# A change to a kernel

A Trainium2 kernel in raw Bass. Each change is traced through the code before it is run; then its result is given, and at the end why.

## The inputs

From the reference program:

~~~python
kernel_name = 'mk_flamingo_gated_d1_seqx_r2_6e1307'
~~~

The reference program's inputs, by name, type and shape:

~~~text
x: float32 [4, 1024, 2048]
ctx_4096: float32 [4, 64, 2048]
g_xattn: float32 [1]
g_ffn: float32 [1]
L0_xattn_Wq: float32 [2048, 2048]
L0_xattn_bq: float32 [2048]
L0_xattn_Wk: float32 [2048, 2048]
L0_xattn_bk: float32 [2048]
L0_ffn_Wq: float32 [64, 2048]
L0_ffn_Wr: float32 [48, 64]
L0_ffn_aux_keys: float32 [512, 64]
L0_ffn_aux_values: float32 [512, 2048]
L0_ffn_Wvd: float32 [128, 2048]
L0_ffn_Wvu: float32 [2048, 128]
L0_ffn_Wu1: float32 [512, 2048]
L0_ffn_bu1: float32 [512]
L0_ffn_Wu2: float32 [1, 512]
L0_ffn_bu2: float32 [1]
L0_ffn_gate_w1: float32 []
L0_ffn_gate_bias: float32 []
L0_ffn_log_rel: float32 [512]
~~~

## The kernel

This version passes the check below. Parts that the changes do not touch are left out, as marked.

~~~python
from contextlib import ExitStack
import concourse.bass as bass
from concourse import mybir
P = 128
D = 2048
KC = D // P
BATCH, SEQ, NCTX = 4, 1024, 64
TILES = BATCH * SEQ // P
PAIRS = TILES // 2
CR = BATCH * NCTX
HU = 512
BOT, RDIM, NSLOT, VB, TOPK = 64, 48, 512, 128, 8
QN = 512
QUADS, LANES = 4, 32
WQ_RING = 3
GROUPS = KC // 4
# ... lines 17 to 34 left out
def f32(ap):
    return ap.bitcast(F32)
def past(engine, sem, n):
    if not (isinstance(n, int) and n <= 0):
        engine.wait_ge(sem, n)
# ... lines 40 to 44 left out
def at(t, i):
    return t[:, bass.ds(i, 1), :].rearrange("p o n -> p (o n)")
class Memory:
    def __init__(self, nc, ctx, tag):
        self.nc, self.ctx, self.tag = nc, ctx, tag
    def sb(self, name, shape, dt=F32):
        return self.ctx.enter_context(self.nc.sbuf_tensor(f"{self.tag}_{name}", shape, dt))
    def ps(self, name, shape=(P, QN), dt=F32):
        return self.ctx.enter_context(self.nc.psum_tensor(f"{self.tag}_{name}", list(shape), dt))
    def sem(self, name):
        return self.ctx.enter_context(self.nc.semaphore(f"{self.tag}_{name}"))
def transpose_group(pe, bank, src, g, ident, rows=P, spread=False):
    for k in range(4):
        c = 4 * g + k
# ... lines 59 to 64 stand in the diff
        rows, T, ctxT, KT = keep["rows"], keep["T"], keep["ctxT"], keep["KT"]
        ident, ones, bias = keep["ident"], keep["ones"], keep["bias_cols"]
        crow = [keep["cent"][:, r * KC // 2:(r + 1) * KC // 2, :].rearrange("p c n -> p (c n)").bitcast(F32)
                for r in range(2)]
        raw = m.sb("bias_rows", [2 * KC, P])
        stats = [m.sb(f"stats{r}", [P, 4, 6]) for r in range(2)]
        mv = [m.sb(f"mv{r}", [P, 2]) for r in range(2)]
        diag = [m.sb(f"diag{r}", [P, P]) for r in range(2)]
        kf = [m.sb(f"key_f32_{u}", [P, CR]) for u in range(2)]
# ... lines 74 to 82 stand in the diff
        rows_in = [m.sem(f"rows_in{u}") for u in range(2)]
        wq_summed, wq_mean = m.sem("wq_summed"), m.sem("wq_mean")
        turned, hi_done, lo_done = m.sem("turned"), m.sem("hi_done"), m.sem("lo_done")
# ... lines 86 to 108 stand in the diff
                    sp.wait_ge(turned, C + GROUPS * (2 * j + u - 1))
                    load(sp, 2 * j + u, u)
            load_wq(sp, io, keep, 0)
            for u in range(2):
                sp.wait_ge(turned, C + GROUPS * (KC + u - 1))
                load_wq(sp, io, keep, u + 1)
        @block.gpsimd
        def _(pool):
            pool.memset(ident[:], 0.0).then_inc(ident_zero, 1)
            pool.memset(ones[:], 1.0).then_inc(ident_done, 1)
            pool.wait_ge(ident_zero, 1)
            pool.affine_select(out=ident[:], in_=ident[:], compare_op=ALU.not_equal, fill=1.0, base=0,
# ... lines 121 to 143 stand in the diff
                    if not first:
                        pe.wait_ge(biased, n - 1)
                    for g in range(GROUPS):
                        pe.wait_ge(lo_done, C + GROUPS * n + g + 1)
                        for c in range(4 * g, 4 * g + 4):
                            ins = split_product(pe, kp[u][:, 0:CR], (T[u][0][:, c, :], T[u][1][:, c, :]),
# ... lines 150 to 167 stand in the diff
        def ctx_part(n, part):
            r, g = n // GROUPS, n % GROUPS
# ... lines 170 to 176 stand in the diff
                                   bank[g][:].rearrange("p (k n) -> p k n", k=4),
                                   ACT.Copy).then_inc(hi_done, 1)
            def key_parts(n, u):
# ... lines 180 to 189 stand in the diff
                        act.wait_ge(wq_mean, 1)
                        wq_high(act, keep, 0).then_inc(next_hi, 1)
            for n in range(C):
# ... lines 193 to 207 stand in the diff
                    dve.tensor_tensor(T[u][1][:, 4 * g:4 * g + 4, :],
                                      bank[g][:].rearrange("p (k n) -> p k n", k=4),
                                      f32(T[u][0][:, 4 * g:4 * g + 4, :]), ALU.subtract).then_inc(lo_done, 1)
            def key_parts(n, u):
                dve.wait_ge(product, n + 1)
                dve.tensor_scalar(kf[u][:], kp[u][:, 0:CR], bias[:, bass.ds(n, 1)], None,
                                  ALU.add).then_inc(biased, 1)
                dve.drain()
                dve.scalar_tensor_tensor(dot[:], kf[u][:], bias[:, bass.ds(KC + n, 1)], dot[:],
                                         ALU.mult, ALU.add).then_inc(dot_done, 1)
                dve.wait_ge(key_hi, n + 1)
                hi = f32(KT[0][:, bass.ds(n, 1), :]).rearrange("p o n -> p (o n)")
                dve.tensor_tensor(KT[1][:, bass.ds(n, 1), :].rearrange("p o n -> p (o n)"), kf[u][:], hi,
                                  ALU.subtract)
            def body(j, last=False):
# ... lines 223 to 228 stand in the diff
                        wq_negative_mean(dve, keep, 0).then_inc(wq_mean, 1)
# ... lines 230 to 242 stand in the diff
                dve.drain()
# ... lines 244 to 257 stand in the diff
                              ATT_SCALE, None, ALU.mult)
def wq_slot(n):
    return (2, 0, 1)[n % WQ_RING]
def load_wq(sp, io, keep, n):
    sp.dma_start(keep["rows"][wq_slot(n)][:], io["Wq"][n * P:(n + 1) * P, :]).then_inc(keep["wq_in"][n % WQ_RING], 16)
def wq_sum(act, keep, n):
    rows = keep["rows"][wq_slot(n)]
    act.wait_ge(keep["wq_in"][n % WQ_RING], 16 * (n // WQ_RING + 1))
    return act.activation(rows[:], rows[:], ACT.Copy, accum_out=keep["wq_sum"][:, n:n + 1])
def wq_negative_mean(dve, keep, n):
    return dve.tensor_scalar(keep["wq_nmean"][:, n:n + 1], keep["wq_sum"][:, n:n + 1], -1.0 / D, None, ALU.mult)
def wq_high(act, keep, n):
    return act.activation(keep["T"][n % 2][0][:].rearrange("p c x -> p (c x)"), keep["rows"][wq_slot(n)][:],
                          ACT.Identity, bias=keep["wq_nmean"][:, n:n + 1])
def wq_low(dve, keep, n):
    hi, lo = (t[:].rearrange("p c x -> p (c x)") for t in keep["T"][n % 2])
    return dve.scalar_tensor_tensor(lo, keep["rows"][wq_slot(n)][:], keep["wq_nmean"][:, n:n + 1], f32(hi),
                                    ALU.add, ALU.subtract)
def score_weights_block(nc, io, scr, keep):
    with ExitStack() as ctx:
        m = Memory(nc, ctx, "sw")
# ... lines 279 to 285 stand in the diff
        out_hi, out_lo = m.sem("out_hi"), m.sem("out_lo")
        block = ctx.enter_context(nc.Block())
        HALVES = [slice(h * KC // 2, (h + 1) * KC // 2) for h in range(2)]
        @block.sync
        def _(sp):
            load_ffn(sp, io, rows, keep["ffn_in"], 0)
            for n in range(WQ_RING, KC):
                if n > WQ_RING:
                    sp.wait_ge(lo_done, n - WQ_RING)
                load_wq(sp, io, keep, n)
            for n in range(1, FFN_RING):
                sp.wait_ge(lo_done, KC - FFN_RING + n)
                load_ffn(sp, io, rows, keep["ffn_in"], n)
            for k in range(KC // 4):
                sp.wait_ge(out_lo, 2 * k + 2)
                for part in range(2):
                    sp.dma_start(scr["mt"][part].rearrange("(c p) n -> p c n", p=P)[:, 4 * k:4 * k + 4, :],
                                 f32(out[part][:, 4 * k:4 * k + 4, :])).then_inc(keep["mt_out"], 16)
# ... lines 304 to 312 stand in the diff
                    pool.dma_start(scr["cent"][part].rearrange("(p c) n -> p c n", c=KC)[:, HALVES[h], :],
                                   f32(ctxT[part][:, HALVES[h], :])).then_inc(keep["cent_out"], 16)
        @block.scalar
        def _(act):
            def row_sum(n):
                wq_sum(act, keep, n).then_inc(row_summed, 1)
            def weights_hi(n):
                act.wait_ge(row_mean, n)
                if n > 1:
                    act.wait_ge(used, n - 1)
                wq_high(act, keep, n).then_inc(hi_done, 1)
            row_sum(1)
            for n in range(1, KC):
# ... lines 326 to 328 left out
                if n == 6:
                    act.wait_ge(summed, 1)
                if n in (6, 7):
                    act.activation(ctxT[0][:, HALVES[n - 6], :], cent[:, HALVES[n - 6], :],
                                   ACT.Copy).then_inc(cent_hi, 1)
            for b in range(KC // 2):
                act.wait_ge(product, b + 1)
                act.activation(out[0][:, 2 * b:2 * b + 2, :], bank[b][:].rearrange("p (c n) -> p c n", c=2),
                               ACT.Copy).then_inc(out_hi, 1)
        @block.vector
        def _(dve):
# ... lines 340 to 342 left out
            def weights_lo(n):
                dve.wait_ge(hi_done, n)
                wq_low(dve, keep, n).then_inc(lo_done, 1)
            row_mean_of(1)
            for n in range(1, KC):
# ... lines 348 to 350 left out
                if n in (6, 7):
                    dve.wait_ge(cent_hi, n - 5)
                    dve.tensor_tensor(ctxT[1][:, HALVES[n - 6], :], cent[:, HALVES[n - 6], :],
                                      f32(ctxT[0][:, HALVES[n - 6], :]), ALU.subtract).then_inc(cent_lo, 1)
            for b in range(KC // 2):
                dve.wait_ge(out_hi, b + 1)
                dve.tensor_tensor(out[1][:, 2 * b:2 * b + 2, :], bank[b][:].rearrange("p (c n) -> p c n", c=2),
                                  f32(out[0][:, 2 * b:2 * b + 2, :]), ALU.subtract).then_inc(out_lo, 1)
        @block.tensor
        def _(pe):
            def step(n, u, first=False, last=False):
                hi, lo = T[u]
                if not first:
                    pe.wait_ge(lo_done, n)
                for c in range(KC):
# ... lines 366 to 368 left out
                    if last and c % 2 == 1:
                        ins.then_inc(product, 1)
# ... lines 371 to 388 left out
def load_ffn(sp, io, rows, sems, n):
    (src, r), u = ffn_jobs(io)[n], ffn_buffer(n)
# ... lines 391 to 393 left out
    else:
        sp.dma_start(rows[u][0:r, :], src).then_inc(sems[u], 16)
def ffn_block(nc, io, scr, keep):
    with ExitStack() as ctx:
        m = Memory(nc, ctx, "fw")
        ident, W = keep["ident"], keep["weights"]
        rows = keep["rows"]
# ... lines 401 to 411 left out
        bank = [m.ps(f"bank{i}") for i in range(GROUPS)]
        ps_av, ps_small, ps_rk, ps_g = m.ps("av"), m.ps("small"), m.ps("rk"), m.ps("g")
        rows_in = keep["ffn_in"]
        small_in, late_in, wvu_stored = m.sem("small_in"), m.sem("late_in"), m.sem("wvu_stored")
        turned, hi_done, lo_done = m.sem("turned"), m.sem("hi_done"), m.sem("lo_done")
        product, av_out, av_turned, av_kept = m.sem("product"), m.sem("av_out"), m.sem("av_turned"), m.sem("av_kept")
        keys_turned, keys_out, wr_turned, wr_out = (m.sem("keys_turned"), m.sem("keys_out"),
                                                    m.sem("wr_turned"), m.sem("wr_out"))
        wr2_done, ak2_done = m.sem("wr2_done"), m.sem("ak2_done")
        rk_ready, rk_out, g_ready = m.sem("rk_ready"), m.sem("rk_out"), m.sem("g_ready")
        slot_f32, slot_hi = m.sem("slot_f32"), m.sem("slot_hi")
        rs1, rs2, q2s = keep["rs1"], keep["rs2"], keep["q2s"]
        row_sum, row_nmean = m.sb("row_sum", [P, 1]), m.sb("row_nmean", [P, 1])
        centred = m.sem("centred")
        block = ctx.enter_context(nc.Block())
# ... lines 427 to 432 left out
        jobs = [(r, dst) for (_, r), dst in zip(ffn_jobs(io), targets)]
        @block.sync
        def _(sp):
            sp.dma_start(wr[:], io["Wr"]).then_inc(small_in, 16)
            sp.dma_start(ak[:], io["aux_keys"].rearrange("(t p) b -> p t b", p=P)).then_inc(small_in, 16)
            for half in range(2):
                sp.dma_start(logr[BOT:BOT + 2, half * NSLOT:(half + 1) * NSLOT],
                             io["log_rel"].rearrange("(a n) -> a n", a=1).broadcast_to([2, NSLOT])
                             ).then_inc(small_in, 16)
            for n in range(FFN_RING, len(jobs)):
                sp.wait_ge(turned, GROUPS * (n - FFN_RING + 1))
                load_ffn(sp, io, rows, rows_in, n)
            for n in ("bu1", "wu2"):
                sp.dma_start(keep[n][:], io[n].rearrange("(a n) -> a n", a=1).broadcast_to([P, HU])
# ... lines 447 to 456 stand in the diff
            def turn_values(k):
                pe.wait_ge(av_out, k + 1)
                if k:
                    pe.wait_ge(av_kept, k)
                for t in range(2):
                    ins = pe.transpose(ps_rk[:, t * P:(t + 1) * P], avT[:, t * P:(t + 1) * P], ident[:])
                ins.then_inc(av_turned, 1)
            for n, (r, _) in enumerate(jobs):
                if n in CENTRED_JOBS:
                    pe.wait_ge(centred, CENTRED_JOBS.index(n) + 1)
                else:
                    pe.wait_ge(rows_in[ffn_buffer(n)], 16 * (n // FFN_RING + 1))
                for g in range(GROUPS):
                    if n:
                        pe.wait_ge(lo_done, GROUPS * (n - 1) + g + 1)
                    transpose_group(pe, bank[g], rows[ffn_buffer(n)], g, ident, r,
                                    n in CENTRED_JOBS).then_inc(turned, 1)
                if n in PRODUCTS:
                    pe.wait_ge(lo_done, GROUPS * n)
# ... lines 476 to 478 left out
                    ins.then_inc(product, 1)
                if n - 1 in PRODUCTS:
                    turn_values(PRODUCTS.index(n - 1))
                if n == 2:
                    pe.wait_ge(small_in, 16 * 4)
                    for t in range(4):
                        ins = pe.transpose(ps_small[0:BOT, t * P:(t + 1) * P], ak[:, t, :], ident[:])
                    ins.then_inc(keys_turned, 1)
                    pe.transpose(ps_g[0:BOT, 0:RDIM], wr[:], ident[0:RDIM, 0:RDIM]).then_inc(wr_turned, 1)
# ... lines 488 to 502 left out
        def _(act):
            def centre(n):
                own, r = rows[ffn_buffer(n)], jobs[n][0]
                act.wait_ge(rows_in[ffn_buffer(n)], 16 * (n // FFN_RING + 1))
                act.activation(own[0:r, :], own[0:r, :], ACT.Copy, accum_out=row_sum[0:r, :])
                act.drain()
                act.activation(row_nmean[0:r, :], row_sum[0:r, :], ACT.Copy, scale=-1.0 / D)
                act.drain()
                act.activation(own[0:r, :], own[0:r, :], ACT.Identity,
                               bias=row_nmean[0:r, 0:1]).then_inc(centred, 1)
            for n, (r, dst) in enumerate(jobs):
# ... lines 514 to 519 left out
                if n == 6:
                    act.wait_ge(product, 1)
                if n == 8:
                    act.wait_ge(product, 2)
                for g in range(GROUPS):
                    act.wait_ge(turned, GROUPS * n + g + 1)
                    act.activation(dst[0][:, 4 * g:4 * g + 4, :],
                                   bank[g][:, 0:4 * r].rearrange("p (k n) -> p k n", k=4),
                                   ACT.Copy).then_inc(hi_done, 1)
                if n == 2:
                    act.wait_ge(small_in, 16 * 4)
                    act.activation(wr2[:, 0:BOT], wr[:], ACT.Copy)
                    act.activation(wr2[:, BOT:2 * BOT], wr[:], ACT.Copy).then_inc(wr2_done, 1)
                    act.activation(ak2[:, :, 0:BOT], ak[:], ACT.Copy, scale=0.125)
                    act.activation(ak2[:, :, BOT:2 * BOT], ak[:], ACT.Copy, scale=0.125).then_inc(ak2_done, 1)
                if n == 7:
# ... lines 536 to 538 left out
                    act.activation(rs2[BOT:BOT + 2, :], logr[BOT:BOT + 2, :], ACT.Copy).then_inc(slot_hi, 1)
        @block.vector
        def _(dve):
            dve.memset(q2s[BOT:BOT + 2, :].bitcast(F32), 1.0)
            for n, (r, dst) in enumerate(jobs):
                if n == CENTRED_JOBS[0]:
                    dve.wait_ge(keep["mt_out"], MT_STORED)
                for g in range(GROUPS):
                    turned_group = bank[g][:, 0:4 * r].rearrange("p (k n) -> p k n", k=4)
                    if n == WVU:
                        dve.wait_ge(turned, GROUPS * n + g + 1)
                        dve.tensor_copy(wvuT[:, 4 * g:4 * g + 4, :], turned_group).then_inc(lo_done, 1)
                    else:
                        dve.wait_ge(hi_done, high_parts(n) + g + 1)
                        dve.tensor_tensor(dst[1][:, 4 * g:4 * g + 4, :], turned_group,
                                          f32(dst[0][:, 4 * g:4 * g + 4, :]), ALU.subtract).then_inc(lo_done, 1)
                if n in PRODUCTS:
                    dve.wait_ge(product, PRODUCTS.index(n) + 1)
# ... lines 557 to 575 left out
                if n == 7:
                    dve.wait_ge(slot_hi, 1)
                    dve.tensor_tensor(rs2[0:BOT, 0:NSLOT], gate2[0:BOT, :], f32(rs1[0:BOT, 0:NSLOT]), ALU.subtract)
                    dve.tensor_tensor(rs2[0:BOT, NSLOT:2 * NSLOT], akT8[0:BOT, :],
                                      f32(rs1[0:BOT, NSLOT:2 * NSLOT]), ALU.subtract)
                    dve.tensor_tensor(rs2[BOT:BOT + 1, :], logr[BOT:BOT + 1, :], f32(rs2[BOT:BOT + 1, :]),
                                      ALU.subtract)
            dve.wait_ge(late_in, 32)
            dve.tensor_scalar(keep["wu2"][:], keep["wu2"][:], 0.5, None, ALU.mult)
# ... lines 585 to 595 stand in the diff
def join_batch_b(sp, scr, done, part, k):
    sp.dma_start(scr["b"][part, :, :, :, k, :],
                 scr[("mt", "cent")[k]][part].rearrange("(p c) (b n) -> p c b n", c=KC, n=NCTX)).then_inc(done, 16)
def load_joined_b(sp, scr, keep, b):
    for part in range(2):
        sp.dma_start(f32(keep["bw"][part][:, :, 0:2 * NCTX]),
                     scr["b"][part, :, :, bass.ds(b, 1), :, :].rearrange("p c o k n -> p c (o k n)")
                     ).then_inc(keep["b_in"], 16)
def load_ctx(sp, scr, keep, b):
    for half in range(2):
        sp.dma_start(f32(keep["ctx_out"][1][half * NCTX:(half + 1) * NCTX, b % 2, :]),
                     scr["ctx"][b * NCTX:(b + 1) * NCTX, :]).then_inc(keep["ctx_in"][b % 2], 16)
def context_high(act, keep, done, b):
    hi, raw = keep["ctx_out"]
    act.wait_ge(keep["ctx_in"][b % 2], 32 * (b // 2 + 1))
    act.activation(hi[:, b % 2, :], f32(raw[:, b % 2, :]), ACT.Copy).then_inc(done, 1)
def context_low(engine, keep, high_done, done, b):
    hi, raw = keep["ctx_out"]
    engine.wait_ge(high_done, b + 1)
    engine.tensor_tensor(raw[:, b % 2, :], f32(raw[:, b % 2, :]), f32(hi[:, b % 2, :]),
                         ALU.subtract).then_inc(done, 1)
def load_batch_b(sp, scr, keep, b):
    for part in range(2):
        for k, name in enumerate(("mt", "cent")):
            sp.dma_start(f32(keep["bw"][part][:, :, k * NCTX:(k + 1) * NCTX]),
                         scr[name][part].rearrange("(p c) n -> p c n", c=KC)[:, :, bass.ds(b * NCTX, NCTX)]
                         ).then_inc(keep["b_in"], 16)
def token_block(nc, io, scr, keep):
    with ExitStack() as ctx:
        m = Memory(nc, ctx, "tk")
        ident = keep["ident"]
        bw, wu, rs1, rs2, av = keep["bw"], keep["wu"], keep["rs1"], keep["rs2"], keep["av"]
        blocks, plain = keep["blocks"], keep["plain"]
# ... lines 629 to 651 left out
        bank = [m.ps(f"bank{i}") for i in range(2)]
        psA, psB = m.ps("hidden_sum"), [m.ps(f"b_sum{u}") for u in range(2)]
        psR, psS, psM = m.ps("router"), m.ps("slots"), m.ps("small")
        cT, tgx = keep["ctxT"], keep["tgx"]
# ... lines 656 to 660 left out
        S = {n: m.sem(n) for n in (
            "cw_product", "cw_padded", "cw_scaled", "cw_high", "cw_low", "cw_stored", "cw_in", "joined", "turned", "x_hi",
            "x_lo", "b_sum", "c_sum",
            "row_sum", "mean", "squares", "rstd1", "neg_scores", "exp", "att", "att_turned", "att_hi", "att_lo",
# ... lines 665 to 669 left out
        mean, var, rstd, learned = (keep["stats"][:, :, k] for k in range(4))
        v = {n: hw[:, k * TILES:(k + 1) * TILES] for k, n in enumerate(names)}
        total, rowsum, half_bu2 = (hw[:, len(names) * TILES + k:len(names) * TILES + k + 1] for k in range(3))
        ps_total = psA
        b_in = keep["b_in"]
        block = ctx.enter_context(nc.Block())
        G = GROUPS
        def load_batch_cw(sp, b):
            for half in range(2):
                sp.dma_start(f32(cw1[half * NCTX:(half + 1) * NCTX, :]),
                             scr["cw"][0, bass.ds(b * NCTX, NCTX), :]).then_inc(S["cw_in"], 16)
# ... lines 681 to 687 stand in the diff
        def _(sp):
            sp.wait_ge(keep["mt_out"], MT_STORED)
            sp.wait_ge(keep["cent_out"], 16 * 4)
            load_batch_b(sp, scr, keep, 0)
            for r in range(2):
                sp.wait_ge(S["cw_low"], r + 1)
                for part, src in ((0, f32(cw_hi[r])), (1, cw_lo[r])):
                    sp.dma_start(scr["cw"][part, r * P:(r + 1) * P, :], src).then_inc(S["cw_stored"], 16)
# ... lines 696 to 698 left out
            for t in range(1, 8):
                load_tile(sp, t)
                if 1 < t < 6:
                    join_batch_b(sp, scr, S["joined"], *divmod(t - 2, 2))
            sp.wait_ge(S["cw_stored"], 64)
            sp.wait_ge(S["joined"], 64)
            with sp.Fori(1, BATCH) as b:
# ... lines 706 to 713 left out
            sp.wait_ge(S["turned"], G * TILES)
# ... lines 715 to 725 left out
        def _(pe):
# ... lines 727 to 738 left out
            def late_query(t):
                pe.wait_ge(S["query"], t + 1)
                past(pe, S["z_out"], t - 1)
                pe.transpose(q_turned_ps, q2, ident[:]).then_inc(S["q_turned"], 1)
# ... lines 743 to 756 left out
            def late_z(t, last=False):
                pe.wait_ge(S["w_out"], t + 1)
                pe.wait_ge(S["q_hi"], t + 1 if last else t + 2)
                pe.wait_ge(S["q_lo"], t + 1 if last else t + 2)
# ... lines 761 to 763 left out
            def tile(t, u, late=True, late_z_too=True, first=False, second=False, j=None):
# ... lines 765 to 785 left out
                pe.transpose(att_turned_ps, att2[u], ident[:]).then_inc(S["att_turned"], 1)
# ... lines 787 to 826 left out
        def _(act):
            def x_hi(t, u, g):
                act.wait_ge(S["turned"], G * t + g + 1)
                act.activation(xT[u][0][:, 4 * g:4 * g + 4, :], bank[g % 2][:].rearrange("p (k n) -> p k n", k=4),
                               ACT.Copy).then_inc(S["x_hi"], 1)
# ... lines 832 to 838 left out
            def late_q_hi(t):
# ... lines 840 to 842 left out
                act.activation(q2s[0:BOT, :], q_turned_ps[0:BOT, :], ACT.Copy).then_inc(S["q_hi"], 1)
            def att_hi(t):
                act.wait_ge(S["att_turned"], t + 1)
                act.activation(attS[:], att_turned_ps, ACT.Copy).then_inc(S["att_hi"], 1)
# ... lines 847 to 849 left out
            def late_w_out(t):
                act.wait_ge(S["w_turned"], t + 1)
                past(act, S["z_sum"], t)
                act.activation(wT, psR[:], ACT.Copy).then_inc(S["w_out"], 1)
# ... lines 854 to 856 left out
            def row_sum(t, u):
                act.wait_ge(keep["plain_in"], 16 * t + 16)
                act.activation(plain[:], plain[:], ACT.Copy, accum_out=rsum[u][:]).then_inc(S["row_sum"], 1)
            def squares(t, u):
                act.wait_ge(S["mean"], t + 1)
# ... lines 862 to 885 left out
            def context_hi(r):
                act.wait_ge(S["cw_scaled"], r + 1)
                act.activation(cw_hi[r], cw[r], ACT.Copy).then_inc(S["cw_high"], 1)
# ... lines 889 to 917 left out
            act.activation(keep["wvu_out"][0], f32(keep["wvu_out"][1]), ACT.Copy).then_inc(keep["wvu_hi"], 1)
# ... lines 919 to 921 left out
        def _(pool):
            def power(out, in_, tmp):
                pool.tensor_tensor(tmp, in_, keep["eps"][:], ALU.add)
                pool.drain()
                return pool.tensor_tensor(out, tmp, keep["minus_half"][:], ALU.pow)
            def first_mean(t, u):
                pool.wait_ge(S["row_sum"], t + 1)
                pool.tensor_tensor(mv[u][:, 0:1], rsum[u][:], keep["inv_d"][:], ALU.mult).then_inc(S["mean"], 1)
            def first_rstd(t, u):
                pool.wait_ge(S["squares"], t + 1)
                pool.tensor_tensor(mv[u][:, 1:2], rsq[u][:], keep["inv_d"][:], ALU.mult)
                pool.drain()
                power(rstd1[u][:], mv[u][:, 1:2], ve1[:]).then_inc(S["rstd1"], 1)
            def late(t, u):
                pool.drain()
# ... lines 937 to 953 left out
            pool.drain()
            pool.memset(keep["inv_d"][:], 1.0 / D)
            pool.drain()
            pool.memset(f32(cw2[NCTX:P, :]), 0.0).then_inc(S["cw_padded"], 1)
            pool.drain()
            pool.memset(keep["eps"][:], EPS).then_inc(S["kept_stats"], 1)
            pool.drain()
# ... lines 961 to 984 left out
        def _(dve):
            def turn_x(t, g):
                dve.transpose(bank[g % 2][:].rearrange("p (c k j) -> p c k j", c=4, j=LANES),
                              blocks[:].rearrange("p (k i c) -> p c k i", k=P // LANES, c=KC)[:, 4 * g:4 * g + 4]
                              ).then_inc(S["turned"], 1)
            def turn_ready(t):
                dve.wait_ge(keep["blocks_in"], 16 * QUADS * (t + 1))
            def x_lo(t, u, g):
                dve.wait_ge(S["x_hi"], G * t + g + 1)
                dve.tensor_tensor(xT[u][1][:, 4 * g:4 * g + 4, :], bank[g % 2][:].rearrange("p (k n) -> p k n", k=4),
                                  f32(xT[u][0][:, 4 * g:4 * g + 4, :]), ALU.subtract).then_inc(S["x_lo"], 1)
            def soft_scores(t, u, batch):
# ... lines 997 to 999 left out
                dve.drain()
# ... lines 1001 to 1003 left out
                dve.drain()
                dve.tensor_reduce(neg_max[:], neg_s, AX.X, ALU.min).then_inc(S["neg_scores"], 1)
            def soft_att(t, u, first):
                dve.wait_ge(S["exp"], t + 1)
                dve.reciprocal(einv[:], esum[:])
                dve.drain()
# ... lines 1010 to 1018 left out
            def late_stats(t, u, batch, first):
# ... lines 1020 to 1022 left out
                dve.tensor_tensor_reduce(junk, psB[u][:, NCTX:2 * NCTX], att2[u][:, 0:NCTX],
                                         keep["cov_scale"][:, 0:1], mvk[u][:, 1:2],
                                         ALU.mult, ALU.add, st2[u][:, 1:2]).then_inc(S["var1"], 1)
                dve.scalar_tensor_tensor(junk2, att2[u][:, 0:NCTX], 1.0, at(keep["mu_scaled"], batch),
                                         ALU.mult, ALU.mult, accum_out=shift[:])
                dve.drain()
                dve.tensor_tensor(st2[u][:, 0:1], shift[:], mvk[u][:, 0:1], ALU.add)
            def late_scale(t, u):
# ... lines 1031 to 1036 left out
                dve.scalar_tensor_tensor(hid[:, UA:HU], psA[:, 0:UB], st2[u][:, 2:3], keep["bu1"][:, UA:HU], ALU.mult,
                                         ALU.add).then_inc(S["hidden"], 1)
            def late_q_lo(t):
                dve.wait_ge(S["q_hi"], t + 1)
                dve.tensor_tensor(qS[BOT:P, :], q_turned_ps[BOT:P, :], f32(qS[BOT:P, :]),
                                  ALU.subtract).then_inc(S["q_lo"], 1)
            def late_poly(t):
                dve.wait_ge(S["square"], t + 1)
                dve.tensor_scalar(act1, act1, 0.044715, 1.0, ALU.mult, ALU.add).then_inc(S["poly"], 1)
            def late_slots(t):
# ... lines 1047 to 1049 left out
                dve.drain()
                dve.match_replace(picked, top8[:], psR[:], PICKED)
                dve.drain()
                dve.tensor_scalar(picked, picked, PICKED, OUT_OF_RANGE, ALU.is_lt, ALU.mult)
                dve.drain()
                dve.tensor_tensor_reduce(ws, psS[:], picked, 1.0, -3.0e38, ALU.add, ALU.max, wmax[:])
                dve.drain()
# ... lines 1057 to 1062 left out
            def late_z(t):
                dve.wait_ge(S["slot_exp"], t + 1)
                dve.reciprocal(winv[:], wsum[:])
                dve.drain()
# ... lines 1067 to 1069 left out
            def gates():
                def op(f, *args, **kw):
                    ins = f(*args, **kw)
                    dve.drain()
# ... lines 1074 to 1079 left out
                dve.tensor_scalar(v["one_plus"], v["ratio"], 1.0, None, ALU.add).then_inc(S["ready"], 1)
                context_low(dve, keep, keep["ctx_hi"], keep["ctx_lo"], 0)
                dve.drain()
# ... lines 1083 to 1090 left out
                dve.tensor_reduce(rowsum, v["log"], AX.X, ALU.add).then_inc(S["log_summed"], 1)
# ... lines 1092 to 1101 left out
                dve.tensor_scalar(v["u"], v["u"], keep["w1"][:, 0:1], keep["gb"][:, 0:1], ALU.mult,
                                  ALU.add).then_inc(S["squashed"], 1)
                dve.wait_ge(keep["wvu_hi"], 1)
                dve.tensor_tensor(keep["wvu_out"][1], f32(keep["wvu_out"][1]), f32(keep["wvu_out"][0]),
                                  ALU.subtract).then_inc(keep["wvu_lo"], 1)
# ... lines 1107 to 1116 left out
            def tile(t, u, j, late=True, late_z_too=True, last=False, first=False, second=False):
# ... lines 1118 to 1140 left out
                if first:
                    x_lo(t + 1, 1 - u, 0)
                    x_lo(t + 1, 1 - u, 1)
                    dve.drain()
# ... lines 1145 to 1165 left out
            def context_lo(r):
                dve.wait_ge(S["cw_high"], r + 1)
                dve.tensor_tensor(cw_lo[r], cw[r], f32(cw_hi[r]), ALU.subtract).then_inc(S["cw_low"], 1)
# ... lines 1169 to 1175 left out
            for g in range(G):
                x_lo(0, 0, g)
                if g < 2:
                    dve.drain()
# ... lines 1180 to 1201 left out
def output_block(nc, io, scr, keep):
    with ExitStack() as ctx:
        m = Memory(nc, ctx, "ob")
        ident = keep["ident"]
# ... lines 1206 to 1214 left out
        stored = [m.sem(f"stored{s}") for s in range(RING)]
        S = {n: m.sem(n) for n in ("scaled", "turned", "hi", "lo", "affine", "summed", "added")}
# ... lines 1217 to 1220 left out
        def _(sp):
            for s in (RING - 2, RING - 1):
                load_x(sp, io, x, x_in, s, s)
            for t in range(RING, TILES):
                b, k = divmod(t, PER_BATCH)
                if k == PER_BATCH - 1 and b + 1 < BATCH:
                    sp.wait_ge(S["summed"], 4 * PER_BATCH * b)
# ... lines 1228 to 1231 left out
        def _(pe):
            def turn(t, u):
                pe.wait_ge(S["scaled"], t + 1)
                pe.transpose(turn_ps[u][:, 0:P], az[u][:, 0:P], ident[:])
                pe.transpose(turn_ps[u][:, P:2 * P], az[u][:, P:2 * P], ident[:]).then_inc(S["turned"], 1)
            def chunk(t, u, n, b):
# ... lines 1238 to 1242 left out
                split_product(pe, po[n][:], (azT[u][:, P:2 * P], zl[u]), (wvu[0][:, cols], wvu[1][:, cols]),
                              False, True).then_inc(S["summed"], 1)
# ... lines 1245 to 1255 left out
        def _(act):
            def hi(t, u):
                act.wait_ge(S["turned"], t + 1)
                act.activation(azT[u], turn_ps[u][:, 0:2 * P], ACT.Copy).then_inc(S["hi"], 1)
# ... lines 1260 to 1279 left out
        def _(dve):
# ... lines 1281 to 1286 left out
            def lo(t, u):
# ... lines 1288 to 1290 left out
                dve.tensor_tensor(zl[u], turn_ps[u][:, P:2 * P], f32(azT[u][:, P:2 * P]),
                                  ALU.subtract).then_inc(S["lo"], 1)
            def add(t, s, n):
                dve.wait_ge(S["summed"], 4 * t + n + 1)
# ... lines 1295 to 1297 left out
                dve.tensor_tensor(x[s][:, cols], x[s][:, cols], po[n][:], ALU.add).then_inc(S["added"], 1)
            scale(0, 0)
            lo(0, 0)
            for t in range(TILES):
# ... lines 1302 to 1309 left out
                add(t, s, 3)
                b, k = divmod(t, PER_BATCH)
                if k == 5 and b + 1 < BATCH:
                    context_low(dve, keep, keep["ctx_hi"], keep["ctx_lo"], b + 1)
def gated_cross_attention_and_memory(nc, io):
    scr = {
        "mt": nc.dram_tensor("scratch_mt", [2, D, CR], F32).ap(),
        "cent": nc.dram_tensor("scratch_centred", [2, D, CR], F32).ap(),
        "b": nc.dram_tensor("scratch_b", [2, P, KC, BATCH, 2, NCTX], F32).ap(),
        "cw": nc.dram_tensor("scratch_cw", [2, CR, CWN], F32).ap(),
        "ctx": nc.dram_tensor("scratch_ctx", [CR, D], F32).ap(),
        "wvu": nc.dram_tensor("scratch_wvu", [P, D], F32).ap(),
    }
    with ExitStack() as outer:
        m = Memory(nc, outer, "k")
        keep = {
            "ident": m.sb("ident", [P, P]), "ones": m.sb("ones", [P, P]),
# ... lines 1327 to 1330 left out
            "rows": [m.sb(f"rows{u}", [P, D]) for u in range(FFN_RING)],
            "Z": [m.sb(f"turned{i}", [P, KC * CR], F32R) for i in range(2)],
        }
        way_out = m.sb("way_out", [P, 2 * CWN], F32R)
        keep["out_rows"] = keep["rows"][2:] + keep["rows"][:2]
        keep["blocks"], keep["plain"] = keep["rows"][2:]
        keep["cw_hi"] = [way_out[:, r * CWN:(r + 1) * CWN] for r in range(2)]
        keep["ctxT"] = [z[:].rearrange("p (c n) -> p c n", n=CR) for z in keep["Z"]]
        for n in ("tgx", "tgf", "w1", "gb", "bu2", "minus_half", "inv_d", "eps", "cov_scale"):
            keep[n] = m.sb(n, [P, 1])
        for n in ("f_x", "f_0", "f_att", "f_z"):
            keep[n] = m.sb(n, [P, TILES])
        for n in ("ctx_hi", "ctx_lo", "ctx_stored", "cent_out", "b_in", "wvu_in", "wvu_hi", "wvu_lo",
                  "mt_out", "blocks_in", "plain_in"):
            keep[n] = m.sem(n)
        for n, count in (("wq_in", WQ_RING), ("ffn_in", FFN_RING), ("ctx_in", 2),
                         ("out_x_in", OUT_RING)):
            keep[n] = [m.sem(f"{n}{i}") for i in range(count)]
# ... lines 1349 to 1354 stand in the diff
            keep["mt_low"] = m.sb("mt_low", [P, KC, CR], F32R)
            keep["KT"].append(m.sb("KT1", [P, KC, CR], F32R))
            keep["T"][0].append(m.sb("T01", [P, KC, P], F32R))
            keep["T"][1] += [m.sb(f"T1{i}", [P, KC, P], F32R) for i in range(2)]
            keep["wq_sum"], keep["wq_nmean"] = m.sb("wq_sum", [P, KC]), m.sb("wq_nmean", [P, KC])
            keys_block(nc, io, scr, keep)
            score_weights_block(nc, io, scr, keep)
        with ExitStack() as second:
            own = keep["out_rows"] if "out_rows" in keep else keep["rows"]
# ... lines 1364 to 1371 left out
            W = keep["weights"] = [m.sb(f"weights{i}", [P, KC * (BW + UB)], F32R) for i in range(2)]
# ... lines 1373 to 1386 left out
_INS = {"x": "x", "ctx_4096": "ctx", "g_xattn": "g_xattn", "g_ffn": "g_ffn", "L0_xattn_Wq": "Wq",
        "L0_xattn_bq": "bq", "L0_xattn_Wk": "Wk", "L0_xattn_bk": "bk", "L0_ffn_Wq": "fWq", "L0_ffn_Wr": "Wr",
# ... lines 1389 to 1392 left out
_SHAPES = {"x": (BATCH * SEQ, D), "ctx": (CR, D), "g_xattn": (1, 1), "g_ffn": (1, 1), "bu2": (1, 1),
# ... lines 1394 to 1400 left out
    arrays, io = {}, {}
# ... lines 1402 to 1406 left out
        io[short] = nc.dram_tensor(f"in_{short}_dram", a.shape, _mybir.dt.from_np(a.dtype), kind="ExternalInput").ap()
# ... lines 1408 to 1411 left out
~~~

## The check

Each version is built for the chip and then run in the instruction-level simulator with its race detector on. The run must end, and the outputs must be finite and agree with the reference within bounds. A version can fail by a data race, a semaphore race, a deadlock, NaN or inf, wrong values, a read of memory that it has not written, or a refusal by the build. The simulator fills memory that was never written with NaN and refuses most reads of bytes that still belong to an earlier tile.

## Change 1, to the kernel above

~~~diff
--- before.py
+++ after.py
@@ -59,6 +59,14 @@
         part = slice(c, D, KC) if spread else slice(c * P, (c + 1) * P)
         ins = pe.transpose(bank[:, k * rows:(k + 1) * rows], src[0:rows, part], ident[0:rows, 0:rows])
     return ins
+def load_in_blocks(sp, src, n, dst, done):
+    view = src.rearrange("(t k j) (q f) -> t q j k f", k=P // LANES, j=LANES, q=QUADS)
+    for q in range(QUADS):
+        sp.dma_start(dst[q * LANES:(q + 1) * LANES, :].rearrange("j (k f) -> j k f", f=QN),
+                     view[bass.ds(n, 1), q].rearrange("o j k f -> (o j) k f")).then_inc(done, 16)
+def turn_blocks(dve, bank, src, g):
+    return dve.transpose(bank[:].rearrange("p (c k j) -> p c k j", c=4, j=LANES),
+                         src[:].rearrange("p (k c i) -> p c k i", k=P // LANES, i=LANES)[:, 4 * g:4 * g + 4])
 def keys_block(nc, io, scr, keep):
     with ExitStack() as ctx:
         m = Memory(nc, ctx, "ky")
@@ -74,9 +82,11 @@
         dot = m.sb("bq_dot", [P, CR])
         bank = [m.ps(f"bank{i}") for i in range(GROUPS)]
         kp = [m.ps(f"keys{u}") for u in range(2)]
+        plain_ps = m.ps("plain")
         ps_small = m.ps("small")
         ps_row, ps_mu, ps_bias = ps_small[:, 0:CR], ps_small[:, CR:2 * CR], ps_small[:, 0:2 * KC]
-        quarters_in, rest_in = m.sem("quarters_in"), m.sem("rest_in")
+        blocks_in, crow_in, plain_turned, plain_out = (m.sem(n) for n in ("blocks_in", "crow_in", "plain_turned",
+                                                                          "plain_out"))
         small_in, ident_zero, ident_done = m.sem("small_in"), m.sem("ident_zero"), m.sem("ident_done")
         diag_done, mu_ready, bias_turned = m.sem("diag_done"), m.sem("mu_ready"), m.sem("bias_turned")
         gates_ready, next_hi = m.sem("gates_ready"), m.sem("next_hi")
@@ -86,23 +96,23 @@
         product, biased, key_hi = m.sem("product"), m.sem("biased"), m.sem("key_hi")
         dot_done, row_done = m.sem("dot_done"), m.sem("row_done")
         block = ctx.enter_context(nc.Block())
-        wk = io["Wk"].rearrange("(t p) d -> t p d", p=P)
         C = 2 * GROUPS
         def load(sp, n, u):
-            sp.dma_start(rows[u][:], wk[bass.ds(n, 1)].rearrange("o p d -> p (o d)")).then_inc(rows_in[u], 16)
+            load_in_blocks(sp, io["Wk"], n, rows[u], rows_in[u])
         @block.sync
         def _(sp):
-            for g in range(GROUPS):
-                sp.dma_start(crow[0][:, g * QN:(g + 1) * QN],
-                             io["ctx"][0:P, g * QN:(g + 1) * QN]).then_inc(quarters_in, 16)
-            sp.dma_start(crow[1], io["ctx"][P:2 * P, :]).then_inc(rest_in, 16)
-            load(sp, 0, 0)
+            for r in range(2):
+                load_in_blocks(sp, io["ctx"], r, rows[2 + r], blocks_in)
+                if r == 0:
+                    load(sp, 0, 0)
+            load(sp, 1, 1)
             sp.dma_start(raw[0:KC, :], io["bk"].rearrange("(c p) -> c p", p=P)).then_inc(small_in, 16)
             sp.dma_start(raw[KC:2 * KC, :], io["bq"].rearrange("(c p) -> c p", p=P)).then_inc(small_in, 16)
             for dst, src in (("tgx", "g_xattn"), ("tgf", "g_ffn"), ("w1", "gate_w1"), ("gb", "gate_bias"),
                              ("bu2", "bu2")):
                 sp.dma_start(keep[dst][:], io[src].broadcast_to([P, 1])).then_inc(small_in, 16)
-            load(sp, 1, 1)
+            for r in range(2):
+                sp.dma_start(crow[r], io["ctx"][r * P:(r + 1) * P, :]).then_inc(crow_in, 16)
             sp.dma_start(scr["ctx"], io["ctx"]).then_inc(keep["ctx_stored"], 16)
             with sp.Fori(1, KC // 2) as j:
                 for u in range(2):
@@ -121,23 +131,10 @@
                                pattern=[[-1, P]], channel_multiplier=1).then_inc(ident_done, 1)
         @block.tensor
         def _(pe):
-            pe.wait_ge(ident_done, 2)
-            for n in range(C):
-                if n == 0:
-                    pe.wait_ge(quarters_in, 16 * GROUPS)
-                if n == GROUPS:
-                    pe.wait_ge(rest_in, 16)
-                if n >= GROUPS:
-                    pe.wait_ge(lo_done, n - GROUPS + 1)
-                transpose_group(pe, bank[n % GROUPS], crow[n // GROUPS], n % GROUPS, ident,
-                                spread=True).then_inc(turned, 1)
-            for g in range(GROUPS):
-                if g == 0:
-                    pe.wait_ge(rows_in[0], 16)
-                pe.wait_ge(lo_done, C + g - GROUPS + 1)
-                transpose_group(pe, bank[g], rows[0], g, ident, spread=True).then_inc(turned, 1)
-            pe.wait_ge(small_in, 16 * 7)
-            pe.transpose(ps_bias[:, 0:2 * KC], raw[:], ident[0:2 * KC, 0:2 * KC]).then_inc(bias_turned, 1)
+            def plain_turn(n):
+                if n:
+                    pe.wait_ge(plain_out, n)
+                transpose_group(pe, plain_ps, crow[n // GROUPS], n % GROUPS, ident, spread=True).then_inc(plain_turned, 1)
             def body(j, first=False, last=False):
                 for u in range(2):
                     n = 2 * j + u
@@ -150,18 +147,19 @@
                                                 (ctxT[0][:, c, :], ctxT[1][:, c, :]), c == 0, c == KC - 1)
                         if g == GROUPS - 1:
                             ins.then_inc(product, 1)
-                        if last and u == 1:
-                            continue
-                        if g == 0:
-                            pe.wait_ge(rows_in[1 - u], 16 * (j + 1 + u))
-                        transpose_group(pe, bank[g], rows[1 - u], g, ident, spread=True).then_inc(turned, 1)
+                        if last:
+                            plain_turn(GROUPS * u + g)
+            pe.wait_ge(ident_done, 2)
+            pe.wait_ge(small_in, 16 * 7)
+            pe.transpose(ps_bias[:, 0:2 * KC], raw[:], ident[0:2 * KC, 0:2 * KC]).then_inc(bias_turned, 1)
             body(0, first=True)
+            with pe.Fori(1, KC // 2 - 1) as j:
+                body(j)
             pe.wait_ge(diag_done, 2)
             for r in range(2):
                 ins = pe.matmul(ps_mu[:, r * P:(r + 1) * P], ones[:], diag[r][:], start=True, stop=True)
             ins.then_inc(mu_ready, 1)
-            with pe.Fori(1, KC // 2 - 1) as j:
-                body(j)
+            pe.wait_ge(crow_in, 32)
             body(KC // 2 - 1, last=True)
             pe.wait_ge(dot_done, KC)
             pe.matmul(ps_row[:, 0:CR], ones[:], dot[:], start=True, stop=True).then_inc(row_done, 1)
@@ -170,7 +168,14 @@
             return ctxT[part][:, 4 * g:4 * g + 4, r * P:(r + 1) * P]
         @block.scalar
         def _(act):
-            def parts_hi(n, u):
+            def plain_copy(n):
+                act.wait_ge(plain_turned, n + 1)
+                r, g = divmod(n, GROUPS)
+                act.activation(keep["ctx_plain"][:, 4 * g:4 * g + 4, r * P:(r + 1) * P],
+                               plain_ps[:].rearrange("p (k n) -> p k n", k=4), ACT.Copy).then_inc(plain_out, 1)
+            def parts_hi(n, u, first=False):
+                if not first:
+                    act.wait_ge(product, n - 1)
                 for g in range(GROUPS):
                     act.wait_ge(turned, C + GROUPS * n + g + 1)
                     act.activation(T[u][0][:, 4 * g:4 * g + 4, :],
@@ -180,10 +185,13 @@
                 act.wait_ge(biased, n + 1)
                 act.activation(KT[0][:, bass.ds(n, 1), :].rearrange("p o n -> p (o n)"), kf[u][:],
                                ACT.Copy).then_inc(key_hi, 1)
-            def body(j, last=False):
+            def body(j, first=False, last=False):
                 for u in range(2):
                     if not (last and u == 1):
-                        parts_hi(2 * j + u + 1, 1 - u)
+                        parts_hi(2 * j + u + 1, 1 - u, first and u == 0)
+                    if last:
+                        for g in range(GROUPS):
+                            plain_copy(GROUPS * u + g)
                     key_parts(2 * j + u, u)
                     if last and u == 0:
                         wq_sum(act, keep, 0).then_inc(wq_summed, 1)
@@ -193,15 +201,23 @@
                 act.wait_ge(turned, n + 1)
                 act.activation(ctx_part(n, 0), bank[n % GROUPS][:].rearrange("p (k n) -> p k n", k=4),
                                ACT.Copy).then_inc(hi_done, 1)
-            parts_hi(0, 0)
+            parts_hi(0, 0, first=True)
             act.wait_ge(small_in, 16 * 7)
             act.activation(keep["tgx"][:], keep["tgx"][:], ACT.Tanh).then_inc(gates_ready, 1)
             act.activation(keep["tgf"][:], keep["tgf"][:], ACT.Tanh).then_inc(gates_ready, 1)
-            with act.Fori(0, KC // 2 - 1) as j:
+            body(0, first=True)
+            with act.Fori(1, KC // 2 - 1) as j:
                 body(j)
             body(KC // 2 - 1, last=True)
         @block.vector
         def _(dve):
+            def turn(src, n):
+                for g in range(GROUPS):
+                    turn_blocks(dve, bank[g], src, g).then_inc(turned, 1)
+            def turn_weights(j, u):
+                dve.drain()
+                dve.wait_ge(rows_in[u], 16 * QUADS * (j + 1))
+                turn(rows[u], 2 * j + u)
             def parts_lo(n, u):
                 for g in range(GROUPS):
                     dve.wait_ge(hi_done, C + GROUPS * n + g + 1)
@@ -223,6 +239,8 @@
                 for u in range(2):
                     if not (last and u == 1):
                         parts_lo(2 * j + u + 1, 1 - u)
+                    if not last:
+                        turn_weights(j + 1, u)
                     key_parts(2 * j + u, u)
                     if last and u == 0:
                         dve.wait_ge(wq_summed, 1)
@@ -230,13 +248,23 @@
                         dve.wait_ge(next_hi, 1)
                         wq_low(dve, keep, 0)
             dve.memset(dot[:], 0.0)
-            for n in range(C):
-                dve.wait_ge(hi_done, n + 1)
-                dve.tensor_tensor(ctx_part(n, 1), bank[n % GROUPS][:].rearrange("p (k n) -> p k n", k=4),
-                                  f32(ctx_part(n, 0)), ALU.subtract).then_inc(lo_done, 1)
+            for r in range(2):
+                dve.wait_ge(blocks_in, 16 * QUADS * (r + 1))
+                if r:
+                    dve.drain()
+                turn(rows[2 + r], r)
+                for n in range(GROUPS * r, GROUPS * r + GROUPS):
+                    dve.wait_ge(hi_done, n + 1)
+                    dve.tensor_tensor(ctx_part(n, 1), bank[n % GROUPS][:].rearrange("p (k n) -> p k n", k=4),
+                                      f32(ctx_part(n, 0)), ALU.subtract).then_inc(lo_done, 1)
+            turn_weights(0, 0)
             parts_lo(0, 0)
+            turn_weights(0, 1)
             dve.wait_ge(bias_turned, 1)
             dve.tensor_copy(bias[:], ps_bias[:, 0:2 * KC])
+            dve.drain()
+            body(0)
+            dve.wait_ge(crow_in, 32)
             for r in range(2):
                 for k in range(4):
                     dve.bn_stats(stats[r][:, k, :], crow[r][:, k * QN:(k + 1) * QN])
@@ -244,14 +272,13 @@
                 dve.bn_aggr(mv[r][:], stats[r][:])
                 dve.drain()
                 dve.tensor_scalar(diag[r][:], ident[:], mv[r][:, 0:1], None, ALU.mult).then_inc(diag_done, 1)
-            body(0)
+            with dve.Fori(1, KC // 2 - 1) as j:
+                body(j)
             dve.wait_ge(mu_ready, 1)
             dve.tensor_copy(keep["mu_all"][:], ps_mu[:, 0:CR])
             dve.wait_ge(gates_ready, 2)
             dve.tensor_scalar(keep["mu_scaled"][:].rearrange("p b n -> p (b n)"), ps_mu[:, 0:CR],
                               keep["tgx"][:, 0:1], None, ALU.mult)
-            with dve.Fori(1, KC // 2 - 1) as j:
-                body(j)
             body(KC // 2 - 1, last=True)
             dve.wait_ge(row_done, 1)
             dve.tensor_scalar(keep["bq_rows"][:].rearrange("p b n -> p (b n)"), ps_row[:, 0:CR],
@@ -279,7 +306,7 @@
         rows, T, KT, ctxT = keep["rows"], keep["T"], keep["KT"], keep["ctxT"]
         cent = f32(keep["cent"][:])
         out = [keep["cent"][:], keep["mt_low"][:]]
-        shifted, summed, cent_hi, cent_lo = m.sem("shifted"), m.sem("summed"), m.sem("cent_hi"), m.sem("cent_lo")
+        summed, cent_hi, cent_lo = m.sem("summed"), m.sem("cent_hi"), m.sem("cent_lo")
         bank = [m.ps(f"mt{i}") for i in range(KC // 2)]
         row_summed, row_mean = m.sem("row_summed"), m.sem("row_mean")
         hi_done, lo_done, used, product = m.sem("hi_done"), m.sem("lo_done"), m.sem("used"), m.sem("product")
@@ -304,9 +331,7 @@
         @block.gpsimd
         def _(pool):
             mean = keep["mu_all"][:].unsqueeze(1).broadcast_to([P, KC, CR])
-            pool.tensor_tensor(cent, f32(ctxT[0][:]), mean, ALU.subtract).then_inc(shifted, 1)
-            pool.wait_ge(shifted, 1)
-            pool.tensor_tensor(cent, cent, f32(ctxT[1][:]), ALU.add).then_inc(summed, 1)
+            pool.tensor_tensor(cent, keep["ctx_plain"], mean, ALU.subtract).then_inc(summed, 1)
             for h in range(2):
                 pool.wait_ge(cent_lo, h + 1)
                 for part in range(2):
@@ -447,10 +472,13 @@
                              ).then_inc(late_in, 16)
             sp.wait_ge(lo_done, GROUPS * (WVU + 1))
             sp.dma_start(scr["wvu"], wvuT.rearrange("p c n -> p (c n)")).then_inc(wvu_stored, 16)
-            for u, load in ((2, load_blocks), (3, load_rows)):
+            for u in (2, 3):
                 last = max(n for n in range(len(jobs)) if ffn_buffer(n) == u)
                 sp.wait_ge(turned, GROUPS * (last + 1))
-                load(sp, io, keep, 0)
+                if u == 2:
+                    load_in_blocks(sp, io["x"], 0, keep["blocks"], keep["blocks_in"])
+                else:
+                    load_rows(sp, io, keep, 0)
             sp.wait_ge(wvu_stored, 16)
         @block.tensor
         def _(pe):
@@ -585,11 +613,6 @@
 def load_x(sp, io, rows, sems, t, u):
     sp.dma_start(rows[u][:], io["x"].rearrange("(t p) d -> t p d", p=P)[bass.ds(t, 1)].rearrange("o p d -> p (o d)")
                  ).then_inc(sems[u], 16)
-def load_blocks(sp, io, keep, t):
-    view = io["x"].rearrange("(t k j) (q f) -> t q j k f", k=P // LANES, j=LANES, q=QUADS)
-    for q in range(QUADS):
-        sp.dma_start(keep["blocks"][q * LANES:(q + 1) * LANES, :].rearrange("j (k f) -> j k f", f=QN),
-                     view[bass.ds(t, 1), q].rearrange("o j k f -> (o j) k f")).then_inc(keep["blocks_in"], 16)
 def load_rows(sp, io, keep, t):
     sp.dma_start(keep["plain"][:], io["x"].rearrange("(t p) d -> t p d", p=P)[bass.ds(t, 1)]
                  .rearrange("o p d -> p (o d)")).then_inc(keep["plain_in"], 16)
@@ -681,7 +704,7 @@
             sp.dma_start(f32(cw2[0:NCTX, :]), scr["cw"][1, bass.ds(b * NCTX, NCTX), :]).then_inc(S["cw_in"], 16)
         def load_tile(sp, t):
             sp.wait_ge(S["turned"], G * t)
-            load_blocks(sp, io, keep, t)
+            load_in_blocks(sp, io["x"], t, keep["blocks"], keep["blocks_in"])
             sp.wait_ge(S["squares"], t)
             load_rows(sp, io, keep, t)
         @block.sync
@@ -1349,6 +1372,7 @@
         with ExitStack() as first:
             m = Memory(nc, first, "a")
             keep["cent"] = m.sb("cent", [P, KC, CR], F32R)
+            keep["ctx_plain"] = keep["z"][:].rearrange("p (c k) v -> p c (k v)", k=2)
             keep["KT"] = [m.sb("KT0", [P, KC, CR], F32R)]
             keep["T"] = [[m.sb("T00", [P, KC, P], F32R)], []]
             m.sb("filler", [P, KC * (BW + UB) - 2 * KC * CR - KC * P])
~~~

### Trace

1. Hunks in order.
 - Helpers: `load_in_blocks` (four DMAs, +64 in all on `done`) and `turn_blocks` (VectorE 32x32 transpose into a bank).
 - keys_block: new PSUM `plain_ps`; semaphores `blocks_in`, `crow_in`, `plain_turned`, `plain_out` replace `quarters_in`, `rest_in`.
 - SP: ctx goes in blocks into `rows[2]`, `rows[3]` on `blocks_in`; Wk goes in blocks into `rows[u]`; `crow` is loaded later on `crow_in`.
 - TensorE: all transposes of ctx and Wk leave; `plain_turn` enters the last trip; the mean matmul moves after the loop.
 - ScalarE: `plain_copy`, a new `product` wait in `parts_hi`, body(0) peeled.
 - VectorE: `turn`, `turn_weights`, context turning; statistics move after body(0).
 - score block: GpSimd takes one subtraction from `ctx_plain`.
 - ffn and token blocks: `load_blocks` becomes `load_in_blocks`. Outer: `ctx_plain` is a view of `keep["z"]`.

2. Does the new layout stay consistent? The load puts src row 32k+j, column 512q+f at partition 32q+j, offset 512k+f. `"p (k c i) -> p c k i"` with i=32, k=4 gives c=16. After the block transpose, partition 32q+i, chunk c, column 32k+j holds d = 512q+32c+i. ctxT and T both use this d, so the keys contraction over (c, p) matches term by term. The centred context needs d = 16p+c, as `"(p c) n"` in scratch says. It now comes from `plain_turn` with `spread=True`, `slice(c, D, KC)`, which is 16p+c. The values agree.

3. Space and shapes. PSUM in keys_block: 4 `bank`, 2 `kp`, `plain`, `ps_small` = 8 banks of 2 KiB, exactly all. `z` must view as [P, 16, 256] = 4096 elements; its allocation is in lines left out. Its writer is `plain_copy`, 8 calls over g=0..3 and r=0,1, each [P, 4, 128], covering all 4096. The GpSimd read follows in the next block, from SBUF, legal for that engine.

4. Bank reuse. `turn_weights(j+1, u)` rewrites `bank[g]` after `parts_lo(2j+u+1)`, which waited for `hi_done` of each group, so ScalarE has read; VectorE's own reads are followed by `dve.drain()`. For the context, r=1 is preceded by eight-step waits `hi_done >= n+1` for n=0..3 and a drain. TensorE no longer touches these banks.

5. Counts of `turned` and `rows_in`. VectorE gives 8 for ctx, then 4 per n. SP reloads `rows[u]` for n=2j+u on `turned >= 8 + 4(n-1)`: n=2 needs 12, which is n=0 turned; n=15 needs 64, n=13 turned. `turn_weights(j+1,u)` waits 64(j+2): for j=0, 128, the second load of that buffer; for j=6, 512, the eighth. Those loads into one buffer never overlap, because the next one waits for the turn of the former. So `rows_in[u]` is sound. `load_wq(0)` into `rows[2]` follows the loop, past `turned >= 64`, so the context there has been turned.

6. T reuse, now that TensorE does not itself pace the turning. `act.wait_ge(product, n - 1)` before writing T for n: n=2 needs product 1, so n=0 is finished; n=15 needs 14, so n=13 is finished. n=0 and 1 skip it with `first`. `parts_lo` follows `hi_done`. Closed.

7. Could the new order deadlock? VectorE body(0): parts_lo(1), turn n=2 (its load needs turned 12, already given), then key_parts(0) on product 1. TensorE gives that from lo_done 12. ScalarE needs `biased` 1 after parts_hi(1). In the last trip ScalarE does parts_hi(15) on product 14, then copies 0..3. TensorE at n=14 does matmuls and `plain_turn(g)`, waiting `plain_out` g. At n=15 copies 4..7 follow likewise. Every wait has an earlier supplier.

8. Moved reads. Statistics read `crow` after `crow_in >= 32`, the full total of two DMAs. `ident` on VectorE: `bias_turned` follows TensorE's `ident_done` wait. The mean matmul writes `ps_small` after `diag_done` 2, issued after VectorE's copy of `ps_bias`. `ps_row` is written after `dot_done` 16, after VectorE has read `ps_mu`. These hold.

9. Now the context load. SP runs
 `for r in range(2): load_in_blocks(sp, io["ctx"], r, rows[2 + r], blocks_in)`
 with only `load(sp, 0, 0)` between, and no wait. Eight DMAs add 16 each to the one semaphore: four fill `rows[2]`, four fill `rows[3]`, total 128. VectorE waits `blocks_in >= 16 * QUADS * (r + 1)`: 64 for r=0, 128 for r=1. Is 64 reached only by the first four?

10. The Trainium skill's DMA page says completion is not FIFO per issuing engine, that each transfer's increment is made of up to 16 separate additions, and that a wait on a semaphore shared by DMAs in flight can pass early by a later DMA's additions. Here each piece has 32 partitions. If three of the first four plus one of the `rows[3]` pieces have landed, the value is 64 while one quadrant of `rows[2]` is still being written. `turn(rows[2], 0)` then reads it. Does an SP wait stand between the two r groups? None is printed; `load(sp, 0, 0)` uses `rows_in[0]` and SP does not wait on it. The removed code kept two semaphores, `quarters_in` waited at its full 64 and `rest_in` at its full 16. The intermediate wait of 64 out of 128 is therefore not determined by particular increments.

11. Remaining places. In the token block the same helper on `keep["blocks_in"]` is safe: `sp.wait_ge(S["turned"], G * t)` before each load means the former four were consumed. The ffn tail loads tile 0 only. `crow_in` and `small_in` (7 DMAs, 112) are waited at the total. GpSimd's single subtraction increments `summed` once; ScalarE waits 1.

12. Weighing: layout, banks, counts of the loop and order of engines close. What remains is the wait for 64 on `blocks_in` while the second group's four DMAs can raise the same semaphore. It stands at the first VectorE read of the kernel, before any other value could go wrong. The unordered read of `rows[2]` is its consequence, but the semaphore itself is what a race detector would name. The forecast is a semaphore race; a pass would require the detector to take one queue's DMAs as completing in order.

Verdict before the run: it fails with a semaphore race (chance of passing: 20 in 100).

### Result

The version failed with a semaphore race.

~~~text
SemaphoreRace: DVE (I-707) waits for semaphore $128 ky_blocks_in >= 64, which can be met by SP (I-52) (incremented it to 16), SP (I-53) (incremented it to 32), SP (I-54) (incremented it to 48), SP (I-55) (incremented it to 64) and also by SP (I-60) (incremented it to 80), SP (I-61) (incremented it to 96), SP (I-62) (incremented it to 112), SP (I-63) (incremented it to 128): on hardware the wait may pass after either.
~~~

## Trying a fix

Steps 9 and 10 found this fault: the DVE wait for 64 on `ky_blocks_in` is the r=0 wait, SP I-52 to I-55 fill `rows[2]`, and I-60 to I-63 fill `rows[3]`. Each group needs its own semaphore, waited at its full 64; that keeps both loads in flight.

~~~diff
--- before.py
+++ after.py
@@ -86,6 +86,6 @@
         ps_small = m.ps("small")
         ps_row, ps_mu, ps_bias = ps_small[:, 0:CR], ps_small[:, CR:2 * CR], ps_small[:, 0:2 * KC]
-        blocks_in, crow_in, plain_turned, plain_out = (m.sem(n) for n in ("blocks_in", "crow_in", "plain_turned",
-                                                                          "plain_out"))
+        blocks_in = [m.sem(f"blocks_in{r}") for r in range(2)]
+        crow_in, plain_turned, plain_out = (m.sem(n) for n in ("crow_in", "plain_turned", "plain_out"))
         small_in, ident_zero, ident_done = m.sem("small_in"), m.sem("ident_zero"), m.sem("ident_done")
         diag_done, mu_ready, bias_turned = m.sem("diag_done"), m.sem("mu_ready"), m.sem("bias_turned")
@@ -103,5 +103,5 @@
         def _(sp):
             for r in range(2):
-                load_in_blocks(sp, io["ctx"], r, rows[2 + r], blocks_in)
+                load_in_blocks(sp, io["ctx"], r, rows[2 + r], blocks_in[r])
                 if r == 0:
                     load(sp, 0, 0)
@@ -250,5 +250,5 @@
             dve.memset(dot[:], 0.0)
             for r in range(2):
-                dve.wait_ge(blocks_in, 16 * QUADS * (r + 1))
+                dve.wait_ge(blocks_in[r], 16 * QUADS)
                 if r:
                     dve.drain()
~~~

Each context semaphore now receives exactly four increments of 16, so a wait for 64 passes only when that whole buffer has landed. The Wk loads reuse `rows_in[u]` only after `turned` shows the previous load consumed, and `crow_in` is waited at its total. The patch adds one semaphore. The remaining risk is a fault hidden behind this first wait, likely in the view of `z` or in the unprinted lines; the printed counts close, so a pass is likely. Chance of passing: 86 in 100.

The patched version passed the check.

The run confirms that the patched version builds, ends within bounds and meets no race in the simulator; it was not run on a chip. The patch cures the fault: 64 is now the full total of each context semaphore. Both context loads still go out with no wait between them, so no overlap and no part of the change is given up. The printed code shows no second place to mend. The doubt about `z` was a guess at left-out lines.

## Why change 1 failed

The rule that decides the case is on the Trainium skill's DMA page: DMAs in flight together finish in no fixed order and add their increments piecemeal, so an intermediate total does not tell which have landed. Before the change, each context semaphore was waited on only at its full total.

On a chip, `turn(rows[2], 0)` could transpose stale bytes of `rows[2]`. The skill page reports such stale reads on trn2 for a shared semaphore; no run of this kernel on a chip is shown.

The trace in hindsight. Step 10 decided it, on the lines found in step 9. Step 4 is false in its words "preceded by eight-step waits `hi_done >= n+1` for n=0..3": that is four waits, with values 1 to 4; the conclusion stands. The other counts recompute: `turned` 12 and 64, `rows_in` 128 and 512, `small_in` 112, 4096 elements of `ctx_plain`. Step 3 left the allocation of `z` to left-out lines; the patched version, which leaves that view unchanged, passed, so it settles the doubt for the build and simulator, as it does the new bank and T ordering.

To carry over. When a change puts several DMA loads on one semaphore and waits for a part of their total, check whether the later group's increments are ordered after that wait, or after the increments that the wait counts. If they are ordered after neither, the wait can pass before the earlier group has landed.
